# Ordering of the Pool engine's head-output low-part subtraction against its probability subtractions in the attention phase

A Trainium2 kernel in raw Bass, reviewed for correctness before it was run.

## The reference

~~~python
import numpy as np
import jax
import jax.numpy as jnp
def _softmax(x, axis=-1):
    return jax.nn.softmax(x, axis=axis)
def _gelu(x):
    return jax.nn.gelu(x, approximate=True)
def _silu(x):
    return jax.nn.silu(x)
def _sigmoid(x):
    return jax.nn.sigmoid(x)
def _layernorm(x, axis=-1, eps=1e-05):
    m = jnp.mean(x, axis=axis, keepdims=True)
    v = jnp.var(x, axis=axis, keepdims=True)
    return (x - m) / jnp.sqrt(v + eps)
def _scatter_add(tgt, idx, src, axis=0):
    return tgt.at[idx].add(src)
def _segment_sum(src, seg, n):
    return jax.ops.segment_sum(src, seg, n)
kernel_name = 'mk_seq_postln_d1_jaxref_r8_859f54'
def setup_inputs(seed: int=0):
    np.random.seed(seed)
    _w = jnp.asarray
    def _L0_attn_setup():
        import jax, jax.numpy as jnp
        import numpy as np
        H = 8
        D = 64
        E = 128
        def sinusoidal_pe(T, d, dtype=jnp.float32):
            pos = jnp.arange(T, dtype=jnp.float32)[:, None]
            div = jnp.exp(jnp.arange(0, d, 2, dtype=jnp.float32) * (-np.log(10000.0) / d))
            ang = pos * div
            pe = jnp.stack([jnp.sin(ang), jnp.cos(ang)], axis=-1).reshape(T, d)
            return pe.astype(dtype)
        key = jax.random.key(seed)
        k1, k2, k3 = jax.random.split(key, 3)
        B, T = (2, 256)
        x = jax.random.normal(k1, (B, T, E), dtype=jnp.float32)
        Wqkv = jax.random.normal(k2, (3 * H * D, E), dtype=jnp.float32) * (1.0 / np.sqrt(E))
        Wo = jax.random.normal(k3, (E, H * D), dtype=jnp.float32) * (1.0 / np.sqrt(H * D))
        return {'x': x, 'Wqkv': Wqkv, 'Wo': Wo}
    _L0_attn_in = _L0_attn_setup()
    def _L0_ffn_setup():
        import jax, jax.numpy as jnp
        import numpy as np
        from jax.scipy.linalg import expm
        D = 128
        E = 6
        K = 2
        H = 2 * D
        A4 = 4 * D
        NROT = 4
        LN_EPS = 1e-05
        def _xavier(key, shape):
            fan_in, fan_out = (shape[-2], shape[-1])
            lim = np.sqrt(6.0 / (fan_in + fan_out))
            return jax.random.uniform(key, shape, jnp.float32, -lim, lim)
        def _layernorm(x, g, b):
            mu = jnp.mean(x, axis=-1, keepdims=True)
            var = jnp.var(x, axis=-1, keepdims=True)
            return (x - mu) * jax.lax.rsqrt(var + LN_EPS) * g + b
        def _moe(xn, gate_w, gate_b, ew1, eb1, ew2, eb2):
            logits = xn @ gate_w + gate_b
            tw, ti = jax.lax.top_k(logits, K)
            tw = jax.nn.softmax(tw, axis=-1)
            w_full = jnp.sum(tw[..., None] * jax.nn.one_hot(ti, E, dtype=tw.dtype), axis=-2)
            h = jax.nn.gelu(jnp.einsum('bsd,edh->besh', xn, ew1) + eb1[None, :, None, :], approximate=False)
            eo = jnp.einsum('besh,ehd->besd', h, ew2) + eb2[None, :, None, :]
            return jnp.einsum('bse,besd->bsd', w_full, eo)
        def _rotate(x, gens):
            for i in range(NROT):
                x = x @ expm(gens[i])
            return x
        key = jax.random.key(seed)
        ks = jax.random.split(key, 16)
        x = jax.random.normal(ks[0], (4, 256, D), jnp.float32)
        gens_raw = _xavier(ks[1], (NROT, D, D))
        gens = 0.5 * (gens_raw - jnp.swapaxes(gens_raw, -1, -2))
        return {'x': x, 'ln_g': jnp.ones((D,), jnp.float32), 'ln_b': jnp.zeros((D,), jnp.float32), 'aw1': _xavier(ks[2], (D, A4)), 'ab1': jnp.zeros((A4,), jnp.float32), 'aw2': _xavier(ks[3], (A4, D)), 'ab2': jnp.zeros((D,), jnp.float32), 'gate_w': _xavier(ks[4], (D, E)), 'gate_b': jnp.zeros((E,), jnp.float32), 'ew1': _xavier(ks[5], (E, D, H)), 'eb1': jnp.zeros((E, H), jnp.float32), 'ew2': _xavier(ks[6], (E, H, D)), 'eb2': jnp.zeros((E, D), jnp.float32), 'gens': gens, 'gc_w': _xavier(ks[7], (2 * D, 1)), 'gc_b': jnp.zeros((1,), jnp.float32)}
    _L0_ffn_in = _L0_ffn_setup()
    _d = {'L0_attn_x': _L0_attn_in['x'], 'L0_attn_Wqkv': _L0_attn_in['Wqkv'], 'L0_attn_Wo': _L0_attn_in['Wo'], 'L0_ffn_ln_g': _L0_ffn_in['ln_g'], 'L0_ffn_ln_b': _L0_ffn_in['ln_b'], 'L0_ffn_aw1': _L0_ffn_in['aw1'], 'L0_ffn_ab1': _L0_ffn_in['ab1'], 'L0_ffn_aw2': _L0_ffn_in['aw2'], 'L0_ffn_ab2': _L0_ffn_in['ab2'], 'L0_ffn_gate_w': _L0_ffn_in['gate_w'], 'L0_ffn_gate_b': _L0_ffn_in['gate_b'], 'L0_ffn_ew1': _L0_ffn_in['ew1'], 'L0_ffn_eb1': _L0_ffn_in['eb1'], 'L0_ffn_ew2': _L0_ffn_in['ew2'], 'L0_ffn_eb2': _L0_ffn_in['eb2'], 'L0_ffn_gens': _L0_ffn_in['gens'], 'L0_ffn_gc_w': _L0_ffn_in['gc_w'], 'L0_ffn_gc_b': _L0_ffn_in['gc_b']}
    _x0 = _d['L0_attn_x']
    _d['L0_attn_x'] = jax.random.normal(jax.random.fold_in(jax.random.key(seed), 1), (1, 2048, 128), dtype=_x0.dtype)
    del _x0
    return _d
def reference(L0_attn_x, L0_attn_Wqkv, L0_attn_Wo, L0_ffn_ln_g, L0_ffn_ln_b, L0_ffn_aw1, L0_ffn_ab1, L0_ffn_aw2, L0_ffn_ab2, L0_ffn_gate_w, L0_ffn_gate_b, L0_ffn_ew1, L0_ffn_eb1, L0_ffn_ew2, L0_ffn_eb2, L0_ffn_gens, L0_ffn_gc_w, L0_ffn_gc_b):
    def _L0_attn_ref(x, Wqkv, Wo):
        import jax, jax.numpy as jnp
        import numpy as np
        H = 8
        D = 64
        E = 128
        def sinusoidal_pe(T, d, dtype=jnp.float32):
            pos = jnp.arange(T, dtype=jnp.float32)[:, None]
            div = jnp.exp(jnp.arange(0, d, 2, dtype=jnp.float32) * (-np.log(10000.0) / d))
            ang = pos * div
            pe = jnp.stack([jnp.sin(ang), jnp.cos(ang)], axis=-1).reshape(T, d)
            return pe.astype(dtype)
        B, T, _ = x.shape
        qkv = jnp.einsum('bte,fe->btf', x, Wqkv)
        qkv = qkv.reshape(B, T, H, 3 * D)
        q, k, v = jnp.split(qkv, 3, axis=-1)
        q = q.transpose(0, 2, 1, 3)
        k = k.transpose(0, 2, 1, 3)
        v = v.transpose(0, 2, 1, 3)
        pe = sinusoidal_pe(T, D, q.dtype)
        q = q + pe[None, None]
        k = k + pe[None, None]
        causal = jnp.tril(jnp.ones((T, T), dtype=bool))
        scores = jnp.einsum('bhtd,bhsd->bhts', q, k) / jnp.sqrt(jnp.asarray(D, q.dtype))
        scores = jnp.where(causal[None, None], scores, jnp.asarray(-jnp.inf, q.dtype))
        probs = jax.nn.softmax(scores, axis=-1)
        attn = jnp.einsum('bhts,bhsd->bhtd', probs, v)
        out = attn.transpose(0, 2, 1, 3).reshape(B, T, H * D)
        out = jnp.einsum('btf,ef->bte', out, Wo)
        return out
    def _L0_ffn_ref(x, ln_g, ln_b, aw1, ab1, aw2, ab2, gate_w, gate_b, ew1, eb1, ew2, eb2, gens, gc_w, gc_b):
        import jax, jax.numpy as jnp
        import numpy as np
        from jax.scipy.linalg import expm
        D = 128
        E = 6
        K = 2
        H = 2 * D
        A4 = 4 * D
        NROT = 4
        LN_EPS = 1e-05
        def _xavier(key, shape):
            fan_in, fan_out = (shape[-2], shape[-1])
            lim = np.sqrt(6.0 / (fan_in + fan_out))
            return jax.random.uniform(key, shape, jnp.float32, -lim, lim)
        def _layernorm(x, g, b):
            mu = jnp.mean(x, axis=-1, keepdims=True)
            var = jnp.var(x, axis=-1, keepdims=True)
            return (x - mu) * jax.lax.rsqrt(var + LN_EPS) * g + b
        def _moe(xn, gate_w, gate_b, ew1, eb1, ew2, eb2):
            logits = xn @ gate_w + gate_b
            tw, ti = jax.lax.top_k(logits, K)
            tw = jax.nn.softmax(tw, axis=-1)
            w_full = jnp.sum(tw[..., None] * jax.nn.one_hot(ti, E, dtype=tw.dtype), axis=-2)
            h = jax.nn.gelu(jnp.einsum('bsd,edh->besh', xn, ew1) + eb1[None, :, None, :], approximate=False)
            eo = jnp.einsum('besh,ehd->besd', h, ew2) + eb2[None, :, None, :]
            return jnp.einsum('bse,besd->bsd', w_full, eo)
        def _rotate(x, gens):
            for i in range(NROT):
                x = x @ expm(gens[i])
            return x
        residual = x
        xn = _layernorm(x, ln_g, ln_b)
        abel = jax.nn.gelu(xn @ aw1 + ab1, approximate=False) @ aw2 + ab2
        nonabel = _rotate(_moe(xn, gate_w, gate_b, ew1, eb1, ew2, eb2), gens)
        combined = jnp.concatenate([abel, nonabel], axis=-1)
        gate = jax.nn.sigmoid(combined @ gc_w + gc_b)
        mixed = abel * (1.0 - gate) + nonabel * gate
        return residual + mixed
    x = L0_attn_x
    x = _layernorm(x + _L0_attn_ref(x, L0_attn_Wqkv, L0_attn_Wo), axis=-1)
    x = _layernorm(x + _L0_ffn_ref(x, L0_ffn_ln_g, L0_ffn_ln_b, L0_ffn_aw1, L0_ffn_ab1, L0_ffn_aw2, L0_ffn_ab2, L0_ffn_gate_w, L0_ffn_gate_b, L0_ffn_ew1, L0_ffn_eb1, L0_ffn_ew2, L0_ffn_eb2, L0_ffn_gens, L0_ffn_gc_w, L0_ffn_gc_b), axis=-1)
    return x
_drawn_inputs = setup_inputs
def setup_inputs(seed=0):
    import zlib
    import numpy as np
    out = dict(_drawn_inputs(seed))
    spreads = {'L0_ffn_ln_g': (1.0, 0.2),
     'L0_ffn_ln_b': (0.0, 0.1),
     'L0_ffn_ab1': (0.0, 0.411),
     'L0_ffn_ab2': (0.0, 0.297),
     'L0_ffn_gate_b': (0.0, 0.336),
     'L0_ffn_eb1': (0.0, 0.549),
     'L0_ffn_eb2': (0.0, 0.411)}
    factors = {}
    for name, (base, spread) in spreads.items():
        noise = np.random.default_rng([zlib.crc32(name.encode()), seed]).standard_normal(out[name].shape)
        drawn = base * np.exp(spread * noise) if base else spread * noise
        out[name] = jnp.asarray(drawn.astype(out[name].dtype))
    for name, factor in factors.items():
        out[name] = (out[name] * factor).astype(out[name].dtype)
    return out
~~~

## The kernel before

This version failed with a data race:

~~~text
RaceCondition: Serialization hazard (Pool instruction with Q7 core 4 writing SBUF partitions 64-79 then Pool instruction with Q7 core 0 writing SBUF partitions 64-79): the earlier instruction is Pool instruction #26 and engine Pool is only synchronized with Pool instructions through #24 when the current instruction issues; two Q7 cores both reading, or both writing, the same 16 SBUF partitions at the same time can corrupt data and hang the Pool engine (seen on trn2 hardware). Make the Pool engine wait for the earlier instruction's completion before it issues the current one.
Earlier instruction:
I-187 :  PL TensorTensor wait:S[pv_done]>=5 out=[dt.float32r@probs_l_set:[[2048, 128], [1, 1024]]] in=[dt.float32@probs_set:[[2048, 128], [1, 1024]], dt.float32r@probs_h_set+2048:[[4096, 128], [1, 1024]]] op=AluOpType.subtract  update:S[probs_low_ready]++1
Current instruction:
I-189 :  PL TensorTensor wait:S[head_out_high_ready]>=1 out=[dt.float32r@oh_set+65536:[[1024, 64], [1, 512]]] in=[dt.float32@o_norm_set:[[1024, 64], [1, 512]], dt.float32r@oh_set:[[1024, 64], [1, 512]]] op=AluOpType.subtract  update:S[head_out_low_ready]++1
~~~

Parts that the change does not touch are left out, as marked.

~~~python
from contextlib import ExitStack
import concourse.bass as bass
from concourse import mybir
F32 = mybir.dt.float32
F32R = mybir.dt.float32r
BF16 = mybir.dt.bfloat16
I32 = mybir.dt.int32
ALU = mybir.AluOpType
ACT = mybir.ActivationFunctionType
AX = mybir.AxisListType
P = 128
T = 2048
E = 128
H = 8
D = 64
CH = 512
NC = T // CH
NT = T // P
TPC = CH // P
NEG = -1e30
LEAD = 22
PAIRS = [2 * (c + 1) for c in range(NC)]
PAIR0 = [sum(PAIRS[:c]) for c in range(NC + 1)]
NP = PAIR0[NC]
UNIT0 = [sum(TPC * (b + 1) for b in range(c)) for c in range(NC + 1)]
NU = UNIT0[NC]
EPS = 1e-5
NA = 4
NX = 6
NXB = 2
NB = NA + NX * NXB
N_SMALL = 9
N_VEC = 5 + NB
NROT = 4
SQUARINGS = 10
HALF = NROT // 2
EARLY = 5
CHOOSE = 12
CHOOSE_TANH = 9
LOGIT_BANK = (5, 7)
EARLY_FEATURES = 3
LAG = 3
RING = 4
NORM_STEPS = (3, 5, 5, 12)
LAYER1 = [P * j if j < NA else 2 * NA * P + P * (j - NA) for j in range(NB)]
LAYER2 = [NA * P + P * j if j < NA else 2 * NA * P + NX * NXB * P + P * (j - NA) for j in range(NB)]
W_COLS = 2 * NB * P
W_PARTS = 8
TURN_AT = {1: 5, 3: 6, 5: 7, 7: 8, 9: 9, 11: 10}
SQUARE_AT = {2: 5, 4: 6, 6: 7, 8: 8, 10: 9}
PRODUCT_AT = {12: 0, 13: 1, 14: 2}
FIRST_TANH_AT = 1
FIRST_WEIGHTS_AT = 3
FEATURES_AT = {0: 2, 2: 3}
LOW_AT = {1: 2, 3: 3}
LOGITS_AT, CHOOSE_AT = 4, 5
CHOOSE_STEPS = (5, 4, 0, 4)
WEIGHTS_AT = {10: 2, 12: 3}
WEIGHTS_LOW_AT = {11: 2, 13: 3}
T_ABEL, T_SPLIT, T_ROTATE, T_NONABEL, T_GATE, T_TANH, T_MIX, T_TURN, T_NORM = 1, 3, 5, 6, 7, 8, 9, 11, 12
def ln_steps(n):
    return 3 * n + 13
def chunk_of(starts, n):
    return max(c for c in range(NC) if starts[c] <= n)
def at(g, per, local):
    i, offset = g
    return i * (2 * per) + (offset * per + local)
def plus(g, n):
    return (g[0], g[1] + n)
def index(g):
    return g[0] * 2 + g[1]
def wait(eng, sem, value):
    if not isinstance(value, int) or value > 0:
        eng.wait_ge(sem, value)
PROJECT = {4: (0, 1), 7: (1, 1), 10: (2, 1), 17: (3, 1)}
TURN = {1: (2, 0), 9: (3, 0), 11: (0, 1), 15: (1, 1)}
OUTPUT = {6: (3, -1), 12: (0, 0), 14: (1, 0), 19: (2, 0)}
def due(table, p, after, cur, nxt, prev):
    for slot, (c, ahead) in table.items():
        if (slot + after) % NP == p:
            ahead -= (slot + after) // NP
            if (nxt if ahead > 0 else prev if ahead < 0 else cur):
                return [(c, ahead)]
    return []
V_LOW = (16, 18)
DONE = {PAIR0[c + 1] + 2: (c, 0) for c in range(NC)}
def attention(nc, acc, ident, pos, qk, v_all, x, w_qkv, w_o, pe2, load_early):
    with ExitStack() as ctx:
        def sb(name, shape, dt=F32):
            return ctx.enter_context(nc.sbuf_tensor(name, shape, dt))
        def psum(name, shape, dt=F32):
            return ctx.enter_context(nc.psum_tensor(name, shape, dt))
        def sem(name):
            return ctx.enter_context(nc.semaphore(name))
        xh = sb("xh", [P, T], F32R)
        xl = sb("xl", [P, T], F32R)
        wth = sb("wth", [P, H, 2, D], F32R)
        wtl = sb("wtl", [P, H, 2, D], F32R)
        woh = sb("woh", [P, H, E], F32R)
        wol = sb("wol", [P, H, E], F32R)
        w_head = sb("w_head", [P, 2, P], F32R)
        wo_head = sb("wo_head", [P, 2, 2, E], F32R)
        v1 = sb("v1", [P, 2, NT, 2 * D], F32R)
        v2 = sb("v2", [P, 2, NT, D], F32R)
        q1 = sb("q1", [P, T], F32R)
        q2 = sb("q2", [P, T], F32R)
        k1 = sb("k1", [P, 2, T], F32R)
        k2 = sb("k2", [P, 2, T], F32R)
        probs = sb("probs", [P, 2, 2, CH])
        probs_h = sb("probs_h", [P, 4, 2, CH], F32R)
        probs_l = sb("probs_l", [P, 2, 2, CH], F32R)
        oh = sb("oh", [P, 2, CH], F32R)
        o_sum = sb("o_sum", [P, CH])
        l_both = sb("l_both", [P, CH])
        l_rows, l_cols = l_both[0:D, :], l_both[D:P, :]
        l_inv = sb("l_inv", [P, CH // 32])
        o_norm = sb("o_norm", [D, 2, CH])
        m_part = sb("m_part", [P, TPC, NC])
        m_max = sb("m_max", [P, 2, TPC])
        m_row = sb("m_row", [TPC, P], F32R)
        ident_b = sb("ident_b", [P, P], BF16)
        mask_kq = sb("mask_kq", [P, 2 * P], BF16)
        mask_qk = sb("mask_qk", [P, P], BF16)
        wvh, wvl = k1[:, 1, 0:CH], k1[:, 1, CH:2 * CH]
        x_tok = probs[:].rearrange("p b j q -> p (b j q)").rearrange("p (n e) -> p n e", e=E)
        wq_raw = acc[:, 0:12 * P].rearrange("p (n e) -> p n e", n=12)
        wo_raw = v_all[:, 0, :, :].rearrange("p t d -> p (t d)").rearrange("p (h r d) -> p h r d", h=H, r=2)
        scores = psum("scores", [P, 2, 2, CH])
        o_ps = psum("o_ps", [P, CH])
        max_ps = psum("max_ps", [P, 2, CH])
        side_ps = psum("side_ps", [P, CH])
        names = """loaded_w_qkv loaded_w_o loaded_x loaded_positions identity_made masks_made ones_beside_v_made
            rows_beside_qk_made sum_cleared setup_turned setup_high_ready setup_low_ready v_projected
            v_copied qk_projected max_scores_ready maxima_turned output_projected scores_ready pv_done
            probs_ready probs_high_ready k_high_ready q_high_ready q_high_doubled head_weights_ready
            head_wo_ready v_high_ready head_out_high_ready head_out_taken probs_low_ready qk_positioned
            q_low_ready k_low_ready tile_max_ready row_max_ready max_row_ready sums_turned sums_inverted
            inverse_spread inverse_turned head_out_normalised head_out_low_ready output_added v_low_ready
            max_row_moved""".split()
        S = {n: sem(n) for n in names}
        block = ctx.enter_context(nc.Block())
        def units(p, cur, nxt):
            for n in (2 * p + LEAD, 2 * p + LEAD + 1):
                if n < NU and cur:
                    yield 0, n
                if n >= NU and nxt:
                    yield 1, n - NU
        def unit_place(u):
            c = chunk_of(UNIT0, u)
            r, j = divmod(u - UNIT0[c], c + 1)
            return c, r, j, (CH if j < c else P * (r + 1))
        def group(n, hi):
            if n < 3:
                if n == 2:
                    return wvh if hi else wvl
                return (wth if hi else wtl)[:, 4 * n:4 * (n + 1), :, :].rearrange("p h s d -> p (h s d)")
            if n < 7:
                return (xh if hi else xl)[:, (n - 3) * CH:(n - 2) * CH]
            return (woh if hi else wol)[:, 4 * (n - 7):4 * (n - 6), :].rearrange("p h e -> p (h e)")
        def high(n):
            return group(n, True)
        GROUPS = 3 + 4 + 2
        @block.sync
        def _(sp):
            w_rows = w_qkv.rearrange("(h s d) e -> s d h e", h=H, s=3)
            for s in range(2):
                sp.dma_start(wq_raw[s * D:(s + 1) * D, 0:H, :], w_rows[s]).then_inc(S["loaded_w_qkv"], 16)
            v_rows = w_rows[2].rearrange("d (n r) e -> r d n e", r=2)
            for r in range(2):
                sp.dma_start(wq_raw[r * D:(r + 1) * D, H:H + H // 2, :], v_rows[r]).then_inc(S["loaded_w_qkv"], 16)
            sp.dma_start(x_tok, x.rearrange("b (n p) e -> p (b n) e", p=P)).then_inc(S["loaded_x"], 16)
            for r in range(2):
                sp.dma_start(wo_raw[:, :, r, :], w_o.rearrange("e (h d) -> e h d", d=D)).then_inc(S["loaded_w_o"], 16)
            sp.dma_start(pos[:], pe2).then_inc(S["loaded_positions"], 16)
            def section(g, cur, nxt):
                for p in range(NP):
                    for c, ahead in due(TURN, p, 0, cur, nxt, False):
                        h = plus(g, ahead)
                        wait(sp, S["max_row_ready"], at(h, NC, c + 1))
                        sp.dma_start(q2[D:D + 1, c * CH:(c + 1) * CH].bitcast(F32), m_row[:].bitcast(F32)).then_inc(S["max_row_moved"], 16)
            sp.wait_ge(S["rows_beside_qk_made"], 3)
            section((0, -1), False, True)
            section((0, 0), True, True)
            with sp.Fori(0,(H - 2) // 2) as i:
                for o in (1, 2):
                    section((i, o), True, True)
            section((0, H - 1), True, False)
            for signal, per_head in (("qk_positioned", NC), ("q_low_ready", NC), ("k_low_ready", NC), ("q_high_doubled", NC), ("k_high_ready", 2 * NC), ("v_low_ready", 2)):
                sp.wait_ge(S[signal], H * per_head)
            load_early(sp)
        @block.gpsimd
        def _(pool):
            pool.memset(ident[:], 0.0).then_inc(S["identity_made"], 1)
            pool.wait_ge(S["identity_made"], 1)
            pool.affine_select(out=ident[:], in_=ident[:], compare_op=ALU.not_equal, fill=1.0, base=0,
                               pattern=[[-1, P]], channel_multiplier=1).then_inc(S["identity_made"], 1)
            pool.memset(ident_b[:], 0.0).then_inc(S["masks_made"], 1)
            pool.memset(mask_kq[:], 0.0).then_inc(S["masks_made"], 1)
            pool.memset(mask_qk[:], 0.0).then_inc(S["masks_made"], 1)
            pool.wait_ge(S["masks_made"], 3)
            pool.affine_select(out=ident_b[:], in_=ident_b[:], compare_op=ALU.not_equal, fill=1.0, base=0,
                               pattern=[[-1, P]], channel_multiplier=1).then_inc(S["masks_made"], 1)
            pool.affine_select(out=mask_kq[:], in_=mask_kq[:], compare_op=ALU.is_ge, fill=NEG, base=-P,
                               pattern=[[1, 2 * P]], channel_multiplier=-1).then_inc(S["masks_made"], 1)
            pool.affine_select(out=mask_qk[:], in_=mask_qk[:], compare_op=ALU.is_ge, fill=NEG, base=0,
                               pattern=[[-1, P]], channel_multiplier=1).then_inc(S["masks_made"], 1)
            pool.wait_ge(S["masks_made"], 6)
            pool.memset(q2[D:P, :].bitcast(F32), 0.0).then_inc(S["rows_beside_qk_made"], 1)
            pool.memset(k2[D:P, :, :].bitcast(F32), 0.0).then_inc(S["rows_beside_qk_made"], 1)
            pool.wait_ge(S["rows_beside_qk_made"], 2)
            pool.memset(k2[D:D + 1, :, :].bitcast(F32), 1.0).then_inc(S["rows_beside_qk_made"], 1)
            pool.wait_ge(S["rows_beside_qk_made"], 3)
            for b in range(2):
                pool.memset(v1[:, b, :, D:2 * D].bitcast(F32), 1.0).then_inc(S["ones_beside_v_made"], 1)
            def section(g, cur, nxt, prev):
                for p in range(NP):
                    for c, ahead in due(DONE, p, 1, cur, nxt, prev):
                        h = plus(g, ahead)
                        pool.wait_ge(S["inverse_turned"], at(h, NC, c + 1))
                        wait(pool, S["head_out_low_ready"], at(h, NC, c - 1))
                        pool.tensor_tensor(o_norm[:, c % 2, :], o_sum[0:D, :], l_rows, ALU.mult).then_inc(S["head_out_normalised"], 1)
                    for c, ahead in due(DONE, p, 3, cur, nxt, prev):
                        h = plus(g, ahead)
                        pool.wait_ge(S["head_out_high_ready"], at(h, NC, c + 1))
                        pool.tensor_tensor(oh[D:P, c % 2, :], o_norm[:, c % 2, :], oh[0:D, c % 2, :], ALU.subtract).then_inc(S["head_out_low_ready"], 1)
                    if cur:
                        c = chunk_of(PAIR0, p)
                        lo = CH // 2 if p == PAIR0[c + 1] - 1 else 0
                        wait(pool, S["probs_high_ready"], at(g, NP, p + 1))
                        wait(pool, S["pv_done"], at(g, NP, p - 1))
                        pool.tensor_tensor(probs_l[:, p % 2, :, lo:CH], probs[:, p % 2, :, lo:CH],
                                           probs_h[:, p % 4, :, lo:CH], ALU.subtract).then_inc(S["probs_low_ready"], 1)
            section((0, -1), False, True, False)
            section((0, 0), True, True, False)
            with pool.Fori(0,(H - 2) // 2) as i:
                for o in (1, 2):
                    section((i, o), True, True, True)
            section((0, H - 1), True, False, True)
            section((0, H), False, False, True)
        @block.scalar
        def _(act):
            for n in range(GROUPS):
                act.wait_ge(S["setup_turned"], n + 1)
                act.activation(high(n), scores[:, n % 4 // 2, n % 2, :], ACT.Copy).then_inc(S["setup_high_ready"], 1)
            def w_copy(g):
                wait(act, S["qk_projected"], at(g, NC, 0))
                for part, w in enumerate((wth, wtl)):
                    act.activation(w_head[:, part, :], w[:, bass.ds(index(g), 1), :, :].rearrange("p h s d -> p (h s d)"),
                                   ACT.Copy).then_inc(S["head_weights_ready"], 1)
            def wo_copy(g):
                wait(act, S["output_projected"], at(g, NC, -NC))
                for part, w in enumerate((woh, wol)):
                    act.activation(wo_head[:, g[1] % 2, part, :], w[:, bass.ds(index(g), 1), :].rearrange("p h e -> p (h e)"),
                                   ACT.Copy).then_inc(S["head_wo_ready"], 1)
            def v_high(g):
                b = g[1] % 2
                wait(act, S["pv_done"], at(g, NP, -NP))
                act.wait_ge(S["v_copied"], NT)
                act.activation(v1[:, b, :, 0:D], v_all[:, bass.ds(index(g), 1), :, :].rearrange("p h t d -> p (h t) d"),
                               ACT.Copy).then_inc(S["v_high_ready"], 1)
            def section(g, cur, nxt, prev, first=False):
                for p in range(NP):
                    for c, ahead in due(DONE, p, 0, cur, nxt, prev):
                        h = plus(g, ahead)
                        act.wait_ge(S["pv_done"], at(h, NP, PAIR0[c + 1]))
                        wait(act, S["head_out_normalised"], at(h, NC, c))
                        act.activation(o_sum[:], o_ps[:], ACT.Copy).then_inc(S["head_out_taken"], 1)
                    if cur:
                        c = chunk_of(PAIR0, p)
                        lo = CH // 2 if p == PAIR0[c + 1] - 1 else 0
                        act.wait_ge(S["scores_ready"], at(g, NP, p + 1))
                        wait(act, S["probs_low_ready"], at(g, NP, p - 1))
                        act.activation(probs[:, p % 2, :, lo:CH], scores[:, p % 2, :, lo:CH], ACT.Exp,
                                       scale=D ** -0.5).then_inc(S["probs_ready"], 1)
                        wait(act, S["pv_done"], at(g, NP, p - 3))
                        act.activation(probs_h[:, p % 4, :, lo:CH], scores[:, p % 2, :, lo:CH], ACT.Exp,
                                       scale=D ** -0.5).then_inc(S["probs_high_ready"], 1)
                    if p == 1 and nxt:
                        w_copy(plus(g, 1))
                    for c, ahead in due(PROJECT, p, 1, cur, nxt, prev):
                        h = plus(g, ahead)
                        ks = slice(c * CH, (c + 1) * CH)
                        act.wait_ge(S["qk_positioned"], at(h, NC, c + 1))
                        for rows in (slice(0, D), slice(D, P)):
                            act.activation(k1[rows, h[1] % 2, ks], qk[D:P, c % 2, :], ACT.Copy).then_inc(S["k_high_ready"], 1)
                    for c, ahead in due(PROJECT, p, 2, cur, nxt, prev):
                        h = plus(g, ahead)
                        qs = slice(c * CH, (c + 1) * CH)
                        wait(act, S["scores_ready"], at(h, NP, PAIR0[c + 1] - NP))
                        act.activation(q1[0:D, qs], qk[0:D, c % 2, :], ACT.Copy).then_inc(S["q_high_ready"], 1)
                        act.activation(q2[0:D, qs], qk[0:D, c % 2, :], ACT.Copy).then_inc(S["q_high_doubled"], 1)
                    if first and p < NT:
                        act.wait_ge(S["v_projected"], p + 1)
                        act.activation(v_all[:, :, p, :], scores[:, p % 4 // 2, p % 2, :].rearrange("p (h d) -> p h d", h=H),
                                       ACT.Copy).then_inc(S["v_copied"], 1)
                    if p == 9 and nxt:
                        wo_copy(plus(g, 1))
                    if p == 15 and nxt:
                        v_high(plus(g, 1))
                    for c, ahead in due(DONE, p, 2, cur, nxt, prev):
                        h = plus(g, ahead)
                        act.wait_ge(S["head_out_normalised"], at(h, NC, c + 1))
                        wait(act, S["output_projected"], at(h, NC, c - 1))
                        act.activation(oh[0:D, c % 2, :], o_norm[:, c % 2, :], ACT.Copy).then_inc(S["head_out_high_ready"], 1)
            section((0, -1), False, True, False, first=True)
            section((0, 0), True, True, False)
            with act.Fori(0,(H - 2) // 2) as i:
                for o in (1, 2):
                    section((i, o), True, True, True)
            section((0, H - 1), True, False, True)
            section((0, H), False, False, True)
        @block.vector
        def _(dve):
            for n in range(GROUPS):
                dve.wait_ge(S["setup_high_ready"], n + 1)
                dve.tensor_tensor(group(n, False), scores[:, n % 4 // 2, n % 2, :], high(n), ALU.subtract).then_inc(S["setup_low_ready"], 1)
            dve.memset(acc[:], 0.0).then_inc(S["sum_cleared"], 1)
            dve.wait_ge(S["sum_cleared"], 1)
            def v_low(g, part):
                dve.wait_ge(S["v_high_ready"], at(g, 1, 1))
                b, ts = g[1] % 2, slice(part * NT // 2, (part + 1) * NT // 2)
                dve.tensor_tensor(v2[:, b, ts, :], v_all[:, bass.ds(index(g), 1), ts, :].rearrange("p h t d -> p (h t) d"),
                                  v1[:, b, ts, 0:D], ALU.subtract).then_inc(S["v_low_ready"], 1)
            def section(g, cur, nxt, prev):
                for p in range(NP):
                    for ahead, u in units(p, cur, nxt):
                        h = plus(g, ahead)
                        c, r, j, width = unit_place(u)
                        if u == UNIT0[c]:
                            wait(dve, S["row_max_ready"], at(h, NC, c))
                        dve.wait_ge(S["max_scores_ready"], at(h, NU, u + 1))
                        dve.tensor_reduce(m_part[:, r, j:j + 1], max_ps[:, u % 2, 0:width], AX.X, ALU.max).then_inc(S["tile_max_ready"], 1)
                        if u + 1 == UNIT0[c + 1]:
                            dve.wait_ge(S["tile_max_ready"], at(h, NU, u + 1))
                            wait(dve, S["maxima_turned"], at(h, NC, c - 1))
                            dve.tensor_reduce(m_max[:, c % 2, :], m_part[:, :, 0:c + 1], AX.X, ALU.max).then_inc(S["row_max_ready"], 1)
                    for c, ahead in due(OUTPUT, p, 0, cur, nxt, prev):
                        h = plus(g, ahead)
                        qs = slice(c * CH, (c + 1) * CH)
                        wait(dve, S["output_added"], at(h, NC, c))
                        dve.wait_ge(S["output_projected"], at(h, NC, c + 1))
                        dve.tensor_tensor(acc[:, qs], acc[:, qs], side_ps[:], ALU.add).then_inc(S["output_added"], 1)
                    for c, ahead in due(TURN, p, 0, cur, nxt, prev):
                        h = plus(g, ahead)
                        wait(dve, S["scores_ready"], at(h, NP, PAIR0[c + 1] - NP))
                        wait(dve, S["max_row_moved"], at(h, 16 * NC, 16 * c))
                        dve.wait_ge(S["maxima_turned"], at(h, NC, c + 1))
                        dve.tensor_scalar(m_row[:], side_ps[0:TPC, 0:P], -1.0, None, ALU.mult).then_inc(S["max_row_ready"], 1)
                    for c, ahead in due(PROJECT, p, 0, cur, nxt, prev):
                        h = plus(g, ahead)
                        wait(dve, S["q_low_ready"], at(h, NC, c - 1))
                        wait(dve, S["k_low_ready"], at(h, NC, c - 1))
                        wait(dve, S["q_high_doubled"], at(h, NC, c - 1))
                        wait(dve, S["k_high_ready"], at(h, 2 * NC, 2 * (c - 1)))
                        dve.wait_ge(S["qk_projected"], at(h, NC, c + 1))
                        dve.tensor_tensor(qk[:, c % 2, :], side_ps[:], pos[:, c * CH:(c + 1) * CH], ALU.add).then_inc(S["qk_positioned"], 1)
                    for c, ahead in due(DONE, p, 0, cur, nxt, prev):
                        h = plus(g, ahead)
                        wait(dve, S["inverse_turned"], at(h, NC, c))
                        dve.wait_ge(S["head_out_taken"], at(h, NC, c + 1))
                        dve.transpose(l_cols, o_sum[D:P, :]).then_inc(S["sums_turned"], 1)
                    for c, ahead in due(PROJECT, p, 2, cur, nxt, prev):
                        h = plus(g, ahead)
                        b, ks = h[1] % 2, slice(c * CH, (c + 1) * CH)
                        dve.wait_ge(S["k_high_ready"], at(h, 2 * NC, 2 * (c + 1)))
                        dve.tensor_tensor(k2[0:D, b, ks], qk[D:P, c % 2, :], k1[D:P, b, ks], ALU.subtract).then_inc(S["k_low_ready"], 1)
                    for c, ahead in due(PROJECT, p, 3, cur, nxt, prev):
                        h = plus(g, ahead)
                        qs = slice(c * CH, (c + 1) * CH)
                        dve.wait_ge(S["q_high_doubled"], at(h, NC, c + 1))
                        dve.tensor_tensor(q1[D:P, qs], qk[0:D, c % 2, :], q1[0:D, qs], ALU.subtract).then_inc(S["q_low_ready"], 1)
                    for c, ahead in due(DONE, p, 0, cur, nxt, prev):
                        h = plus(g, ahead)
                        dve.wait_ge(S["sums_turned"], at(h, NC, c + 1))
                        dve.reciprocal(l_inv[D:P, :], l_cols.rearrange("p (b j) -> p b j", j=32)[:, :, 0]).then_inc(S["sums_inverted"], 1)
                        dve.wait_ge(S["sums_inverted"], at(h, NC, c + 1))
                        dve.tensor_copy(l_cols.rearrange("p (b j) -> p b j", j=32),
                                        l_inv[D:P, :].unsqueeze(2).to_broadcast([D, CH // 32, 32])).then_inc(S["inverse_spread"], 1)
                        dve.wait_ge(S["inverse_spread"], at(h, NC, c + 1))
                        wait(dve, S["head_out_normalised"], at(h, NC, c))
                        dve.transpose(l_rows, l_cols).then_inc(S["inverse_turned"], 1)
                    if p in V_LOW and nxt:
                        v_low(plus(g, 1), V_LOW.index(p))
            dve.wait_ge(S["loaded_positions"], 16)
            section((0, -1), False, True, False)
            section((0, 0), True, True, False)
            with dve.Fori(0,(H - 2) // 2) as i:
                for o in (1, 2):
                    section((i, o), True, True, True)
            section((0, H - 1), True, False, True)
            section((0, H), False, False, True)
        @block.tensor
        def _(pe):
            pe.wait_ge(S["identity_made"], 2)
            for n in range(GROUPS):
                if n >= 4:
                    pe.wait_ge(S["setup_low_ready"], n - 3)
                if n == 0:
                    pe.wait_ge(S["loaded_w_qkv"], 64)
                if n == 3:
                    pe.wait_ge(S["loaded_x"], 16)
                if n == 7:
                    pe.wait_ge(S["loaded_w_o"], 32)
                for j in range(4):
                    if n < 3:
                        src = wq_raw[:, 4 * n + j, :]
                    elif n < 7:
                        src = x_tok[:, 4 * (n - 3) + j, :]
                    else:
                        src = wo_raw[:, 4 * (n - 7) + j, :, :].rearrange("p r d -> p (r d)")
                    last = pe.transpose(scores[:, n % 4 // 2, n % 2, j * P:(j + 1) * P], src, ident[:])
                last.then_inc(S["setup_turned"], 1)
            def v_tile(n):
                if n == 0:
                    pe.wait_ge(S["setup_low_ready"], GROUPS)
                if n >= 4:
                    pe.wait_ge(S["v_copied"], n - 3)
                ts = slice(n * P, (n + 1) * P)
                for k, (a, w) in enumerate(((xh, wvh), (xh, wvl), (xl, wvh))):
                    last = pe.matmul(scores[:, n % 4 // 2, n % 2, :], a[:, ts], w, start=(k == 0), stop=(k == 2))
                last.then_inc(S["v_projected"], 1)
            def project(h, c):
                xs = slice(c * CH, (c + 1) * CH)
                for k, (w, a) in enumerate(((0, xh), (0, xl), (1, xh))):
                    last = pe.matmul(side_ps[:], w_head[:, w, :], a[:, xs], start=(k == 0), stop=(k == 2))
                last.then_inc(S["qk_projected"], 1)
# ... lines 427 to 443 left out
            def output(h, c):
                pe.wait_ge(S["head_out_low_ready"], at(h, NC, c + 1))
                if c == 0:
                    pe.wait_ge(S["head_wo_ready"], at(h, 2, 2))
# ... lines 448 to 450 left out
            def score_pair(h, p):
                c = chunk_of(PAIR0, p)
                b = h[1] % 2
                if p == PAIR0[c]:
                    pe.wait_ge(S["max_row_moved"], at(h, 16 * NC, 16 * (c + 1)))
                    pe.wait_ge(S["k_low_ready"], at(h, NC, c + 1))
                wait(pe, S["probs_high_ready"], at(h, NP, p - 1))
                for j in range(2):
                    kb = 2 * (p - PAIR0[c]) + j
# ... lines 460 to 471 left out
            def pv_pair(h, p):
                c = chunk_of(PAIR0, p)
                b = h[1] % 2
                pe.wait_ge(S["probs_low_ready"], at(h, NP, p + 1))
                if p == PAIR0[c]:
                    wait(pe, S["head_out_taken"], at(h, NC, c))
# ... lines 478 to 491 left out
            def section(g, cur, nxt, prev, first=False):
                before = [("output_added", at(plus(g, -1), NC, NC - 1))] if prev else [("qk_positioned", at(g, NC, NC))] if cur else []
                def side_bank(evacuated, value):
                    if before:
                        wait(pe, S[before[0][0]], before[0][1])
                    before[:] = [(evacuated, value)]
                for p in range(NP):
                    if cur:
                        score_pair(g, p)
# ... lines 501 to 517 left out
                    if p < 2 and prev:
                        pv_pair(plus(g, -1), NP - 2 + p)
            pe.wait_ge(S["masks_made"], 6)
            section((0, -1), False, True, False, first=True)
# ... lines 522 to 569 left out
class Early:
# ... lines 571 to 580 left out
    def load(self, sp, x, ln_g, ln_b, aw1, ab1, aw2, ab2, gate_w, gate_b, ew1, eb1, ew2, eb2, gens, gc_w, gc_b):
        S = self.sems
# ... lines 583 to 594 left out
        A, X = NA * P, NX * NXB * P
# ... lines 596 to 600 left out
def feed_forward(nc, early, acc, ident, eb2, out):
    with ExitStack() as ctx:
        def sb(name, shape, dt=F32):
            return ctx.enter_context(nc.sbuf_tensor(name, shape, dt))
        def sem(name):
            return ctx.enter_context(nc.semaphore(name))
# ... lines 607 to 663 left out
        ps = ctx.enter_context(nc.psum_tensor("ps_ffn", [P, 8, CH], F32))
# ... lines 665 to 676 left out
        S = {n: sem("ffn_" + n) for n in names}
# ... lines 678 to 697 left out
        PART = W_COLS // W_PARTS
# ... lines 699 to 1188 left out
def transformer_block(nc, x, w_qkv, w_o, ln_g, ln_b, aw1, ab1, aw2, ab2, gate_w, gate_b, ew1, eb1, ew2, eb2,
                      gens, gc_w, gc_b, pe2, out):
    ffn_arrays = (x, ln_g, ln_b, aw1, ab1, aw2, ab2, gate_w, gate_b, ew1, eb1, ew2, eb2, gens, gc_w, gc_b)
    with ExitStack() as ctx:
        def sb(name, shape):
            return ctx.enter_context(nc.sbuf_tensor(name, shape, F32))
# ... lines 1195 to 1199 left out
        loaded = {name: ctx.enter_context(nc.semaphore(name)) for name in ("early_x_loaded", "early_generators_loaded",
# ... lines 1201 to 1204 left out
_INS = ["L0_attn_x", "L0_attn_Wqkv", "L0_attn_Wo", "L0_ffn_ln_g", "L0_ffn_ln_b", "L0_ffn_aw1", "L0_ffn_ab1",
# ... lines 1206 to 1214 left out
def kernel(**inputs):
# ... lines 1216 to 1221 left out
    args = [nc.dram_tensor(name, a.shape, F32, kind="ExternalInput").ap() for name, a in arrays.items()]
    args.append(nc.dram_tensor("out", (1, T, E), F32, kind="ExternalOutput").ap())
# ... lines 1224 to 1227 left out
~~~

## The change

The Pool engine writes the low half of the normalised head output to partitions 64–127 from inputs on partitions 0–63, between subtractions that cover all 128 partitions. The change makes Pool wait until its earlier `probs_low_ready` work has completed before it issues that instruction. It then waits for the instruction's own `head_out_low_ready` increment before going on to the next pair. This keeps two Q7 cores from writing the same 16 partitions at the same time.

~~~diff
--- before.py
+++ after.py
@@ -221,9 +221,11 @@
                         pool.tensor_tensor(o_norm[:, c % 2, :], o_sum[0:D, :], l_rows, ALU.mult).then_inc(S["head_out_normalised"], 1)
                     for c, ahead in due(DONE, p, 3, cur, nxt, prev):
                         h = plus(g, ahead)
                         pool.wait_ge(S["head_out_high_ready"], at(h, NC, c + 1))
+                        pool.wait_ge(S["probs_low_ready"], at(g, NP, p))
                         pool.tensor_tensor(oh[D:P, c % 2, :], o_norm[:, c % 2, :], oh[0:D, c % 2, :], ALU.subtract).then_inc(S["head_out_low_ready"], 1)
+                        pool.wait_ge(S["head_out_low_ready"], at(h, NC, c + 1))
                     if cur:
                         c = chunk_of(PAIR0, p)
                         lo = CH // 2 if p == PAIR0[c + 1] - 1 else 0
                         wait(pool, S["probs_high_ready"], at(g, NP, p + 1))
~~~

## The check

The check is the build for the chip, then a run in the instruction-level simulator with its race detector on. The run must end, and the outputs must be finite and agree with the reference within bounds. The ways it can end:

A. it passes
B. a data race: two accesses to the same memory (SBUF, PSUM or DRAM) that nothing orders, a PSUM bank conflict among them
C. a semaphore race: a wait that different increments can meet, or an increment or clear that is not ordered with a wait and can change what the wait sees
D. deadlock or hang: instructions wait on each other for ever, whether the build finds the cycle, the simulator stops, or the run times out
E. NaN or inf turns up in an output or on the way
F. wrong values: finite, but they differ from the reference by more than the check allows
G. a read of memory that was never written or still holds another tile's data, or an access out of bounds
H. the build refuses the kernel: no space, an operand or instruction that the hardware rules do not allow, or a check of the builder such as low-precision accumulation
I. the chip stops the program with an error

## The review, before the run

**What the change must order.** `oh[D:P, c % 2, :]` takes its inputs from partitions 0–63, and cores 0–3 write partitions 64–127. `probs_l` covers 128 partitions, so cores 4–7 write those same partitions. The Trainium skill's "GPSIMD Engine Reference" says that consecutive Pool instructions are no barrier between cores, so a semaphore wait is needed on both sides.

**Side before, sections with `cur` true.** In section g, the `probs_l` of pair p is issued after the `due(DONE, p, 3, ...)` block.
- Before that block at slot p, `20*index(g) + p` increments of `probs_low_ready` have been issued.
- `at(g, NP, p)` is exactly that number. At head 0, p = 7, it is 7, which covers pair 6, the earlier instruction in the reported race.
- Inside the `Fori`, `i*40 + o*20 + p` gives the same count. For p = 5 with the previous head's c = 3, the value is built from g, which is right while g is running.

**Side after.** `pool.wait_ge(S["head_out_low_ready"], at(h, NC, c + 1))` is built from h, the head whose chunk is being finished. The count after this increment is `4*index(h) + c + 1`, so the wait is met by the instruction just issued. The following `probs_l` is then ordered.

**Other Pool neighbours.** The `o_norm` product reads and writes partitions 0–63 on cores 0–3, so it shares no partitions across cores with `probs_l`. Its result reaches the `oh` subtraction through `head_out_normalised` and ScalarE's `head_out_high_ready`. The setup memsets and selects are untouched and precede the instruction that failed before.

**Drain section.** The last call is `section((0, H), False, False, True)`, and here the counts need numbers.
- `DONE` has slot 22 for c = 3. With `after` = 3, (22 + 3) % 20 = 5 and `ahead` = −1, so `prev` = True makes the block run at p = 5 with h = (0, 7).
- `wait_ge(S["head_out_high_ready"], at(h, NC, 4))` needs 32. ScalarE supplies the 32nd increment in its own drain section at p = 4, so this wait is met.
- The new wait is built from g = (0, 8): `at((0, 8), 20, 5)` = 8·20 + 5 = 165.
- `probs_low_ready` is incremented only under `if cur:`. The sections with `cur` are (0,0), six in the loop, and (0,7): 8 × 20 = 160 increments in all.
- `cur` is False in the drain section, so no further increment exists. No other engine increments this semaphore.

Pool therefore waits for 165 while the semaphore stays at 160. `head_out_low_ready` stays at 31, and `output` on TensorE for head 7, chunk 3 needs 32. VectorE's last `output_added` then never comes, and the attention block cannot end. The wait would have to be capped at the 160 increments that exist, or left to the `cur` case.

**Earlier sections.** `section((0, -1), False, True, False)` finds nothing due, because both `cur` and `prev` are False. In section (0,0), p = 5 is skipped because `prev` is False. Every other trip asks only for increments that Pool has already issued, so nothing blocks before the drain.

**Races before the stop.** Both orderings hold through all eight heads, and no buffer changes its writer. The remaining doubt is a fault elsewhere in unchanged attention code that the earlier stop at head 0 had hidden. Shapes, dtypes, numerics and memory use are unchanged, and the new waits take the same register form as the existing ones.

**Least trusted place.** `pool.wait_ge(S["probs_low_ready"], at(g, NP, p))` at p = 5 of the drain section: 165 wanted, 160 available.

Chances: A 2%, B 4%, C 1%, D 90%, E 0.5%, F 1%, G 0.5%, H 0.5%, I 0.5%.

Forecast: D

## The result

The version deadlocked.

~~~text
DeadlockException: Deadlock detected!
simulate(): machine quiescent with 11 timeline(s) still parked — deadlock:
  core 0 I-2587: parked on SemWait { wait: SyncWait { sync_type: semaphore, id: 121, ant_name: Some("output_projected"), wait_mode: sem_ge_imm, wait_value: Some(32), wait_reg: None }, receive_overhead_ns: 7 }
  core 0 I-4692: parked on DeviceAcquire { device: Engine { engine: PE, component: WAIT_STAGE }, role: OTHER, parts: DeviceParts { mask: 65535, mode: 0 } }
  core 0 I-4692: parked on SemWait { wait: SyncWait { sync_type: semaphore, id: 146, ant_name: Some("head_out_low_ready"), wait_mode: sem_ge_imm, wait_value: Some(32), wait_reg: None }, receive_overhead_ns: 29 }
  core 0 I-4693: parked on DeviceAcquire { device: Engine { engine: PE, component: WAIT_STAGE }, role: OTHER, parts: DeviceParts { mask: 65535, mode: 0 } }
  core 0 I-4695: parked on DeviceAcquire { device: Engine { engine: Pool, component: WAIT_STAGE }, role: OTHER, parts: DeviceParts { mask: 65535, mode: 0 } }
  core 0 I-4697: parked on DeviceAcquire { device: Engine { engine: DVE, component: WAIT_STAGE }, role: OTHER, parts: DeviceParts { mask: 65535, mode: 0 } }
  core 0 I-4698: parked on DeviceAcquire { device: Engine { engine: PE, component: WAIT_STAGE }, role: OTHER, parts: DeviceParts { mask: 65535, mode: 0 } }
  core 0 I-4700: parked on SemWait { wait: SyncWait { sync_type: semaphore, id: 97, ant_name: Some("barrier_Pool_Activation_PE_DVE_SP_release"), wait_mode: sem_ge_imm, wait_value: Some(1), wait_reg: None }, receive_overhead_ns: 4 }
  core 0 I-4706: parked on SemWait { wait: SyncWait { sync_type: semaphore, id: 97, ant_name: Some("barrier_Pool_Activation_PE_DVE_SP_release"), wait_mode: sem_ge_imm, wait_value: Some(1), wait_reg: None }, receive_overhead_ns: 0 }
  core 0 I-628: parked on SemWait { wait: SyncWait { sync_type: semaphore, id: 134, ant_name: Some("probs_low_ready"), wait_mode: sem_ge_imm, wait_value: Some(165), wait_reg: None }, receive_overhead_ns: 35 }
  The program has branches, so an instruction said to be still to come may never run.
  Core 0: PL is stuck at I-628 (TensorTensor, kernel.py:226): probs_low_ready (Sem134) is 160 and must be >= 165. Everything found on this core that adds to it has run; PL I-622 (TensorTensor, kernel.py:233) is the last in program order.
[cut]
~~~

## The repair

A later version passed the same check. Against the failing version:

~~~diff
--- before.py
+++ after.py
@@ -216,19 +216,19 @@
                 for p in range(NP):
                     for c, ahead in due(DONE, p, 1, cur, nxt, prev):
                         h = plus(g, ahead)
                         pool.wait_ge(S["inverse_turned"], at(h, NC, c + 1))
                         wait(pool, S["head_out_low_ready"], at(h, NC, c - 1))
                         pool.tensor_tensor(o_norm[:, c % 2, :], o_sum[0:D, :], l_rows, ALU.mult).then_inc(S["head_out_normalised"], 1)
                     for c, ahead in due(DONE, p, 3, cur, nxt, prev):
                         h = plus(g, ahead)
                         pool.wait_ge(S["head_out_high_ready"], at(h, NC, c + 1))
-                        pool.wait_ge(S["probs_low_ready"], at(g, NP, p))
+                        pool.wait_ge(S["probs_low_ready"], at(g, NP, p if cur else 0))
                         pool.tensor_tensor(oh[D:P, c % 2, :], o_norm[:, c % 2, :], oh[0:D, c % 2, :], ALU.subtract).then_inc(S["head_out_low_ready"], 1)
                         pool.wait_ge(S["head_out_low_ready"], at(h, NC, c + 1))
                     if cur:
                         c = chunk_of(PAIR0, p)
                         lo = CH // 2 if p == PAIR0[c + 1] - 1 else 0
                         wait(pool, S["probs_high_ready"], at(g, NP, p + 1))
                         wait(pool, S["pv_done"], at(g, NP, p - 1))
                         pool.tensor_tensor(probs_l[:, p % 2, :, lo:CH], probs[:, p % 2, :, lo:CH],
                                            probs_h[:, p % 4, :, lo:CH], ALU.subtract).then_inc(S["probs_low_ready"], 1)
~~~

## Why

**The lines at fault.** The change added `pool.wait_ge(S["probs_low_ready"], at(g, NP, p))` before the `oh` subtraction. The value counts the `probs_l` instructions issued so far as `20*index(g) + p`. That count holds only while section g issues one `probs_l` per slot, and that instruction sits under `if cur:`.

**Where the count breaks.** `DONE` is {4: c 0, 8: c 1, 14: c 2, 22: c 3}. With `after` = 3, chunk 3 falls on slot 25, which is p = 5 of the next section with `ahead` = −1. For head 7 that section is the drain, `section((0, H), False, False, True)`.
- The wait asks for `at((0, 8), 20, 5)` = 8·20 + 5 = 165.
- `probs_low_ready` is raised only by the `probs_l` line. The sections with `cur` true are (0,0), six in the `Fori` and (0,7), so 8 × 20 = 160 increments exist.
- In the drain `cur` is False, so neither p = 0 to 4 nor any later slot adds one.

The tool prints the same numbers: `probs_low_ready (Sem134) is 160 and must be >= 165`, at `kernel.py:226`. It adds that everything found that raises the semaphore has run, the last in program order being line 233. By the diff's line numbers, 226 is the `oh` subtraction and 233 is the `probs_l` subtraction.

**What then stops.** This is not a cycle. All 160 increments lie before the waiter in Pool's order, and none follows.
- Pool's parked instruction carries the 32nd `head_out_low_ready`: head 7, chunk 3, 4·7 + 4.
- I-4692 waits for that 32. It matches `pe.wait_ge(S["head_out_low_ready"], at(h, NC, c + 1))` in `output` on TensorE, which stands before the projection.
- I-2587 waits for `output_projected` >= 32. In the lines shown, that value belongs to VectorE's final addition into `acc`.
- Two other printed entries, I-4700 and I-4706, are parked on the release of the barrier over all engines.

**The repair.** The one changed line is `at(g, NP, p if cur else 0)`. In the drain it gives 160, which is met when the last `probs_l` of head 7 completes. That instruction is the one the `oh` subtraction must follow there, so the ordering is kept. Where `cur` is True the value is unchanged. The line cures the fault rather than hiding it.

The wait after the subtraction on `head_out_low_ready` stays as it was. It is built from h, the head being finished, and is met by the instruction just issued. It has no part in the deadlock.

**The earlier race.** The failing run reached the drain without reporting the race again, and the repaired version passed with both waits in place. Whether one of the two would have been enough is not run. The parked entry for I-2587 names no engine, the report is cut, and some of TensorE's lines are left out. None of this affects the 165 against 160.

## On a chip

Yes: the Pool engine would wait for a count that no instruction supplies, and the kernel would never finish. This rests on the counts in the code and on the Trainium skill's "Debugging Trainium Hangs", which lists unsatisfiable semaphore waits among the usual causes of a hang and describes the execution timeout that follows. No chip run is shown.

## The review in hindsight

The review was right in letter and in cause. The deciding step was to evaluate the new wait in the drain section separately from the sections where `cur` is True: "Pool therefore waits for 165 while the semaphore stays at 160." The tool printed both numbers.

It found that section by following `DONE` slot 22 plus 3 to p = 5 with `ahead` = −1. It then set g = (0, 8) against h = (0, 7), and checked that the only incrementing line is guarded by `if cur:`.

It also predicted the stalls downstream: `head_out_low_ready` at 31 where `output` needs 32, and VectorE's last `output_added` never coming. Its proposed cap at 160 is the value the repair uses. No real flaw shows.

## What to carry to other kernels

When a wait is added to a software-pipelined section, evaluate its value in the first and last sections too, where the code that raises the semaphore may be switched off. A value built from the running section's index can count increments that a drain section never makes. Compare the largest value asked for with the total number of increments in the program. In the drain, ask for no more than the increments that come before the wait, and check that the ordering is kept rather than dropped.
